# A change to a kernel

A Trainium2 kernel in raw Bass. Each change is traced through the code before it is run; then its result is given, and at the end why.

## The inputs

From the reference program:

~~~python
kernel_name = 'mk_vit_tower_postln_d2_tok_img768_r4_195dc9'
~~~

The reference program's inputs, by name, type and shape:

~~~text
x: float32 [8, 3, 128, 128]
L0_tok_w_patch: float32 [768, 192]
L0_tok_b_patch: float32 [192]
L0_tok_g1: float32 [192]
L0_tok_beta1: float32 [192]
L0_tok_w_qkv: float32 [192, 2304]
L0_tok_w_out: float32 [768, 192]
L0_tok_b_out: float32 [192]
L0_tok_g2: float32 [192]
L0_tok_beta2: float32 [192]
L0_tok_w_ff1: float32 [192, 768]
L0_tok_b_ff1: float32 [768]
L0_tok_w_ff2: float32 [768, 192]
L0_tok_b_ff2: float32 [192]
L0_attn_wq: float32 [4, 192, 192]
L0_attn_wk: float32 [4, 192, 192]
L0_attn_wv: float32 [4, 192, 192]
L0_attn_wo: float32 [4, 192, 192]
L0_attn_w_gate: float32 [192, 768]
L0_attn_w_up: float32 [192, 768]
L0_ffn_v_w: float32 [192]
L0_ffn_v_b: float32 []
L0_ffn_gate_w: float32 [192, 8]
L0_ffn_gate_b: float32 [8]
L0_ffn_w1: float32 [8, 192, 768]
L0_ffn_b1: float32 [8, 768]
L0_ffn_w2: float32 [8, 768, 192]
L0_ffn_b2: float32 [8, 192]
L0_ffn_out_w: float32 [2, 192]
L0_ffn_out_b: float32 [192]
L0_ffn_bk_scale: float32 [192]
L1_attn_log_slope: float32 [12]
L1_attn_Wq: float32 [192, 192]
L1_attn_Wk: float32 [192, 192]
L1_attn_Wv: float32 [192, 192]
L1_attn_Wo: float32 [192, 192]
L1_attn_Wg1: float32 [192, 16]
L1_attn_Wg2: float32 [16, 192]
L1_attn_ln_w: float32 [192]
L1_attn_ln_b: float32 [192]
L1_ffn_moe0_W1: float32 [192, 768]
L1_ffn_moe0_b1: float32 [768]
L1_ffn_moe0_W2: float32 [768, 192]
L1_ffn_moe0_b2: float32 [192]
L1_ffn_A1_W: float32 [5, 192, 768]
L1_ffn_A1_b: float32 [5, 768]
L1_ffn_A2_W: float32 [5, 768, 192]
L1_ffn_A2_b: float32 [5, 192]
L1_ffn_G_W: float32 [6, 192, 2]
L1_ffn_mids: int32 [64]
~~~

## The kernel

This version passes the check below. Parts that the changes do not touch are left out, as marked.

~~~python
from contextlib import ExitStack
import numpy as np
import concourse.bass as bass
from concourse import mybir
F32 = mybir.dt.float32
I32 = mybir.dt.int32
F32R = mybir.dt.float32r
ALU = mybir.AluOpType
ACT = mybir.ActivationFunctionType
AX = mybir.AxisListType
P = 128
B, C, IMG, PATCH = 8, 3, 128, 16
GRID = IMG // PATCH
S = GRID * GRID
T = B * S
NT = T // P
# ... lines 17 to 20 left out
PAIRS = H // 2
# ... lines 22 to 36 left out
def vit_tower(nc, a, out):
    ctx = ExitStack()
    with ctx:
# ... lines 40 to 45 left out
            def take(*dims, rows=P):
                n = int(np.prod(dims))
                v = region[0:rows, at[0]:at[0] + n]
                at[0] += n
                assert at[0] <= region.shape[1], at[0]
                names = ["a", "b", "c", "d", "e"][:len(dims)]
                if len(dims) > 1:
                    v = v.rearrange(f"p ({' '.join(names)}) -> p {' '.join(names)}", **dict(zip(names, dims)))
                return v
            return take
        ps = ctx.enter_context(nc.psum_tensor("ps", [P, 8, 512], F32))
# ... lines 57 to 59 left out
        xT = sb("xT", [P, 2, T])
# ... lines 61 to 69 left out
        parity = sb("parity", [P, 2])
        bc = {n: sb("bc_" + n, [P, D]) for n in
              ("b_patch", "b_out", "b_ff2", "ln_w", "ln_b", "m0_b2")}
        gateb = sb("gateb", [P, EM])
        slopes = sb("slopes", [P, H])
        slope = sb("slope", [P, PAIRS])
        dist = sb("dist", [P, S])
        decay = sb("decay", [P, 8, S])
        front = sb("front", [P, 22960])
        wide_at = nc.sbuf_base
        wide = sb("wide", [P, 9216])
        turned_at = nc.sbuf_base
        turned = sb("turned", [P, 9216])
        take = carve(front)
        wqkv = take(2, 3 * H * DH0)
        wout = take(PAIRS, D)
        wpatch = take(2, C, D)
# ... lines 87 to 93 stand in the diff
        pT0 = take(2, NT, P)
        mx0 = take(2, B)
        take = carve(front[:, 9600:])
        xr = take(C, 1024)
        xpT = take(2 * C, T)
        xq = take(C, GRID, P)
        ffh = carve(front[:, 9600 + PAIRS * T:])(NF, T)
        rawo = carve(front[:, 19600:])(2, EA, 2, PAIRS * DH)
        del take
        take = carve(front)
        kbd = take(B, 4, S)
        kbdB = take(B, 2, S)
        vbd = take(2, NT, PAIRS, 2, 2 * DH + 1)
        qm = take(2, B, 2, S)
        p1 = take(2, PAIRS, 2, S)
        pT1 = take(2, PAIRS, P)
        mx1 = take(2, 2 * PAIRS)
        rc1 = take(2, 2 * PAIRS)
        o1 = take(2, 2, PAIRS, DH)
        oT1 = take(2, T)
        fT = take(EA, 2, T)
# ... lines 115 to 138 left out
        xs = Split(halves[:, xs_at:xs_at + 4 * T], T, True)
        w1x = [Split(halves[:, w_at[k]:w_at[k] + 3 * MLP], MLP) for k in (1, 0)]
        xs0 = Split(halves[:, HALF:HALF + 4 * T], T, True)
        wqkx = Split(halves[:, 0:HALF], 2 * H * DH0)
        wffx = Split(halves[:, HALF + 4 * T:HALF + 4 * T + 3 * MLP], MLP)
# ... lines 144 to 147 left out
        take = carve(front[:, last_at:])
# ... lines 149 to 152 left out
        take = carve(front)
        hT = take(2, NF, T)
        a1w = take(5, 2, MLP)
        a2w = take(5, NF, D)
        take = carve(turned[:, xs_at + 4 * T:])
        km3 = take(2, B, 2, S)
        q3 = take(2, T)
        vbd3 = carve(turned)(B, PAIRS, 2, DH)
        assert B * PAIRS * 2 * DH <= w_at[0] and w_at[0] + 3 * MLP <= xs_at
        take = carve(turned[:, w_at[0]:w_at[0] + 3 * MLP])
        g1T = take(T)
        gate3 = take(2, T)
        takew = carve(wide)
        E3 = takew(2, 4, 4, S), takew(2, 4, 4, S)
        take = carve(turned)
        hc = take(2 * T)
# ... lines 169 to 171 left out
        take = carve(small)
# ... lines 173 to 183 left out
        combT = take(T)
# ... lines 185 to 198 left out
        line = sb("line", [16, 5, T])
        vrow, vrev, frow = line[0:1, 0, :], line[0:1, 1, :], line[0:3, 2, :]
        take = carve(line[0:16, 3:5, :].rearrange("p a b -> p (a b)"))
# ... lines 202 to 210 left out
        names = """wpatch_in rows_in bcast_in wout_in ff_in raw_in rawg_in small_in
# ... lines 212 to 216 left out
            q0_mm k0_mm v0_mm q0_done k0_done v0_done s0_mm sub0 exp0 p0_done t0_mm pT0_done
            pv0_mm oT0_done zeros_made
# ... lines 219 to 255 left out
        def _(sp):
# ... lines 257 to 273 left out
            for g in range(2):
                w = heads_of(a["w_qkv"], 3, g)
                for dst, rows, m in ((wqkv[:, 0], slice(0, P), 3), (wqkv[0:DB, 1], slice(P, D), 3),
                                     (wqkv[DB:P, 1, 0:2 * H * DH0], slice(P, D), 2)):
# ... lines 278 to 321 left out
            for e in range(EM):
# ... lines 323 to 325 left out
                for r0, n, at in ((0, P, slice(0, P)), (P, DB, slice(0, DB)), (P, DB, slice(DB, P))):
# ... lines 327 to 346 left out
        def _(pool):
            steps = [0]
            def link(ins):
                steps[0] += 1
                ins.then_inc(s["pool_step"], 1)
                pool.wait_ge(s["pool_step"], steps[0])
            told = {}
            def tell(ins, name):
                told[name] = told.get(name, 0) + 1
                ins.then_inc(s[name], 1)
                pool.wait_ge(s[name], told[name])
            link(pool.memset(ident[:, :], 0.0))
            tell(pool.affine_select(out=ident[:, :], in_=ident[:, :], compare_op=ALU.not_equal, fill=1.0, base=0,
                                    pattern=[[-1, P]], channel_multiplier=1), "ident_made")
            tell(pool.memset(rowc[:, :], 0.0), "rows_zero")
# ... lines 362 to 364 left out
            for h in range(2):
                r = slice(64 * h, 64 * h + 64)
# ... lines 367 to 378 left out
            tell(pool.memset(a2bc, 0.0), "consts_made")
# ... lines 380 to 382 left out
            tell(pool.memset(wvo3[DB:P, 1, 1, :], 0.0), "pad_made")
# ... lines 384 to 387 left out
            for g in range(3):
                r = slice(32 * g, 32 * g + 32)
# ... lines 390 to 393 left out
            tell(ins, "sel_made")
            lns = [0]
            def rsqrt(g, rows=P, n=2):
                lns[0] += 1
                i = slice(2 * g, 2 * g + n)
                pool.wait_ge(s["var_ready"], lns[0])
                link(pool.tensor_scalar(rstd[0:rows, i], mv[0:rows, i, 1], EPS, None, ALU.add))
                tell(pool.tensor_tensor(rstd[0:rows, i], rstd[0:rows, i], neghalf[0:rows, i], ALU.pow), "rstd_ready")
            def norm():
                rsqrt(0)
                rsqrt(1)
            def add_bias(name, n):
                pool.wait_ge(s["ln_done"], NT * n)
                if n == 1:
                    pool.wait_ge(s["bcast_in"], 6 * 16)
                for i in range(NT):
# ... lines 410 to 421 stand in the diff
                for e in range(EA):
                    ins = pool.tensor_copy(rawo[0:n, c, e].rearrange("p h (a d) -> p h a d", a=PAIRS),
                                           raw[0:n, c, e, 3, :].rearrange("p (a h d) -> p h a d", a=PAIRS, h=2))
            tell(ins, "rawo_done")
            pool.wait_ge(s["k0_mm"], PAIRS)
            link(pool.memset(wT[0][DB:P, 1, :], 0.0))
            tell(pool.memset(wT[1][DB:P, 1, :], 0.0), "pad_made")
            norm()
            add_bias("b_ff2", 2)
            pool.wait_ge(s["h_mm"], NF)
            link(pool.memset(wT[2][DB:P, 1, :], 0.0))
            tell(pool.memset(wT[3][DB:P, 1, :], 0.0), "pad_made")
            link(pool.memset(kbd, 0.0))
            link(pool.memset(kbdB, 0.0))
            link(pool.memset(qm[DB:P, 1], 0.0))
            link(pool.memset(vbd, 0.0))
            for k in range(2):
                for im in range(2):
                    r = slice(64 * im, 64 * im + 64)
# ... lines 441 to 443 left out
            tell(ins, "zeros_made")
            pool.wait_ge(s["decay_exp"], 1)
            for h in range(2):
                r = slice(64 * h, 64 * h + 64)
# ... lines 448 to 451 left out
            tell(ins, "decay_done")
# ... lines 453 to 459 left out
            tell(pool.memset(a1w[DB:P, :, 1, :], 0.0), "pad_made")
# ... lines 461 to 466 left out
            tell(pool.memset(vbd3, 0.0), "zeros_made")
# ... lines 468 to 471 left out
            tell(ins, "bias_added")
            norm()
            pool.wait_ge(s["y_half"], 2)
            tell(pool.memset(hcT, 0.0), "zeros_made")
# ... lines 476 to 480 left out
        def _(act):
            for c in range(C):
                act.wait_ge(s["xr_T"], 2 * c + 2)
                act.activation(patch_out(c, 1), patch_in(c, 1), ACT.Copy).then_inc(s["xpT_act"], 1)
            def weights_high(w, raw_w):
                act.activation(w.high, raw_w[:, 0, 0:w.high.shape[1]], ACT.Copy).then_inc(s["wx_hiA"], 1)
                act.activation(w.both, raw_w[:, 1, 0:w.high.shape[1]], ACT.Copy).then_inc(s["wx_hi"], 1)
            def heads_high(g):
                act.wait_ge(wqkv_in[g], 48)
                act.activation(heads_of(wqkx.high, 2, g), heads_of(wqkv[:, 0], 3, g)[:, 0:2],
                               ACT.Copy).then_inc(s["wx_hiA"], 1)
                act.activation(heads_of(wqkx.both, 2, g), heads_of(wqkv[:, 1], 3, g)[:, 0:2],
                               ACT.Copy).then_inc(s["wx_hi"], 1)
            def tokens_out(n, x, bank, norm=None):
                def out_of(dst, src, c):
                    if norm is None:
                        return act.activation(dst, src, ACT.Copy)
# ... lines 498 to 503 left out
                out_of(x.both, ps[:, bank + 1, :], 1).then_inc(s["xs_hi"], 1)
            heads_high(0)
            def turned_weights(e):
                act.wait_ge(s["wt_mm"], e + 1)
                at0 = WT_BANK[e]
                act.activation(wT[e][:, 0, 0:2 * D], ps[:, at0, 0:2 * D], ACT.Copy)
                act.activation(wT[e][:, 0, 2 * D:3 * D], ps[:, at0 + 1, 0:D], ACT.Copy)
                act.activation(wT[e][0:DB, 1, 2 * D:3 * D], ps[0:DB, at0 + 1, D:2 * D], ACT.Copy)
                act.activation(wguT[e][:, 0, :], ps[:, at0 + 4, 0:2 * D], ACT.Copy).then_inc(s["wt_act"], 1)
            act.wait_ge(s["colc_done"], 1)
            tokens_out(1, xs0, 6, norm=0)
            def exp0(hp):
                act.wait_ge(s["sub0"], hp + 1)
                act.activation(p0[:, hp % 2], p0[:, hp % 2], ACT.Exp, scale=DH0 ** -0.5).then_inc(s["exp0"], 1)
            def pT_out(hp):
                act.wait_ge(s["t0_mm"], hp + 1)
                if hp >= 2:
# ... lines 521 to 536 stand in the diff
                    act.wait_ge(s["pv0_mm"], hp - 1)
                act.activation(v0[:, hp % 2].rearrange("p a b -> p (a b)"), ps[:, 2, :],
                               ACT.Copy).then_inc(s["v0_done"], 1)
            v0_out(0)
            q0_out(0)
            exp0(0)
            for hp in range(PAIRS):
                if hp + 1 < PAIRS:
                    q0_out(hp + 1)
                    v0_out(hp + 1)
                pT_out(hp)
                if hp + 1 < PAIRS:
                    exp0(hp + 1)
                if hp == 0:
                    heads_high(1)
            act.wait_ge(s["ff_in"], 64)
            weights_high(wffx, wff1)
# ... lines 554 to 567 left out
            act.activation(xT[:, 0, :], ps[:, 6, :], ACT.Copy).then_inc(s["xT_act"], 1)
            def k_out(e):
                for c, (r0, n) in enumerate(CH):
# ... lines 571 to 573 left out
                    for g in range(n // 32):
                        r = slice(32 * g, 32 * g + 32)
                        src = ps[DB + 32 * g:DB + 32 * g + 32, 5, :] if c else ps[r, 4, :]
                        ins = act.activation((kbdB if c else kbd)[r, :, g, :],
                                             src.rearrange("p (b j) -> p b j", b=B), ACT.Copy)
                    ins.then_inc(s["qk1_act"], 1)
            def v_out(e):
                for j in range(2):
# ... lines 582 to 584 left out
                    for im in range(2):
                        r = slice(64 * im, 64 * im + 64)
                        ins = act.activation(
                            vbd[r, e % 2, 2 * j:2 * j + 2, :, im, 0:2 * DH],
                            ps[r, 5 + j, 0:2 * D].rearrange("p (m a d) -> p m a d", m=2, a=PAIRS), ACT.Copy)
                    ins.then_inc(s["v1_done"], 1)
            def exp1(n):
                act.wait_ge(s["sub1"], n + 1)
                act.activation(p1[:, n % 2], p1[:, n % 2], ACT.Exp).then_inc(s["exp1"], 1)
            def pT1_out(n):
                act.wait_ge(s["t1_mm"], n + 1)
                if n >= 2:
                    act.wait_ge(s["pv1_mm"], n - 1)
                act.activation(pT1[:, n % 2].rearrange("p (a b) c -> p a (b c)", a=2), ps[:, 0:2, 0:3 * P],
                               ACT.Copy).then_inc(s["pT1_done"], 1)
            act.wait_ge(s["dist_ready"], 2)
            for p in range(PAIRS):
                ins = act.activation(decay[:, p, :], dist[:, :], ACT.Exp, scale=slope[:, p:p + 1])
            ins.then_inc(s["decay_exp"], 1)
            def w1_high(e):
                act.wait_ge(w1_in[e % NSLOT], 48 * (e // NSLOT + 1))
                if e >= 2:
# ... lines 607 to 613 stand in the diff
            N1 = NT * EA
            for n in range(N1 + 2):
                e, t = divmod(n, NT)
                if t == 0 and 0 < n < NT * EA:
                    v_out(e)
                    exp1(n)
                if t == NT - 1 and e < EA - 1:
                    k_out(e + 1)
                if n < NT * EA:
                    pT1_out(n)
                if t < NT - 1 and n + 1 < NT * EA:
                    exp1(n + 1)
                if t == 1 and e >= 1:
                    act.wait_ge(s["wo1_mm"], 2 * e - 1)
                    act.activation(fT[:, e - 1, 0, :], ps[:, 2, :], ACT.Copy).then_inc(s["fT_act"], 1)
                if n in (N1 - 3, N1 - 2):
# ... lines 630 to 633 left out
                act.activation(gsb[:, i, :], ps[:, 3 + i, 0:D], ACT.Silu).then_inc(s["silu_done"], 1)
            tokens_out(4, xs, 0)
            act.wait_ge(s["lg_sub"], 1)
            act.activation(lg, lg, ACT.Exp).then_inc(s["lg_exp"], 1)
            for e in range(EM):
                if e >= 2:
                    act.wait_ge(s["y_mm"], e - 1)
                hidden(hT[:, e % 2], R_MOE + NF * e, ACT.Gelu_apprx_tanh)
                if e + 2 < EM:
                    w1_high(e + 2)
                if e == EM - 2:
                    act.wait_ge(s["s3_in"], 16 * 20)
                    act.wait_ge(s["w1_lo"], EM)
                    weights_high(w3x, wqk3)
            act.activation(spare[:, :], neghalf[:, 0:1], ACT.Silu)
            act.wait_ge(s["m0_in"], 64)
# ... lines 650 to 656 stand in the diff
                    r = slice(64 * h, 64 * h + 64)
                    ins = act.activation(vbd3[r, 4 * j:4 * j + 4, :, h, :],
                                         ps[r, 4 + j, 0:4 * PAIRS * DH].rearrange("p (b a d) -> p b a d", b=4, a=PAIRS),
                                         ACT.Silu)
                ins.then_inc(s["v3_done"], 1)
            def keys(c, n, bank):
                for h in range(2):
                    ins = act.activation(km3[0:n, c, :, h, :], ps[0:n, bank, :].rearrange("p (b j) -> p b j", b=B),
                                         ACT.Silu, scale=parity[0:n, h:h + 1])
                return ins
            act.wait_ge(s["gate1_mm"], 1)
            keys(1, DB, 3).then_inc(s["q3_done"], 1)
            act.wait_ge(s["q3_mm"], 1)
            act.activation(q3[:, 0, :], ps[:, 0, :], ACT.Silu).then_inc(s["q3_done"], 1)
            act.wait_ge(s["q3_mm"], 2)
            keys(0, P, 1).then_inc(s["q3_done"], 1)
# ... lines 673 to 680 left out
            for k in range(2):
                act.wait_ge(s["hc_mm"], k + 1)
                act.activation(hc[:, k * T:(k + 1) * T], ps[:, 6 + k, :], ACT.Gelu).then_inc(s["hc_done"], 1)
# ... lines 684 to 695 left out
        def _(dve):
            steps = [0]
            def link(ins):
                steps[0] += 1
                ins.then_inc(s["dve_step"], 1)
                dve.wait_ge(s["dve_step"], steps[0])
# ... lines 702 to 714 left out
            def weights_low(w, raw_w, n):
                k = w.high.shape[1]
                dve.wait_ge(s["wx_hiA"], n)
                dve.tensor_tensor(w.low, raw_w[:, 0, 0:k], w.high.bitcast(F32), ALU.subtract)
                dve.wait_ge(s["wx_hi"], n)
                dve.tensor_tensor(w.both[DB:P], raw_w[DB:P, 1, 0:k], w.both[DB:P].bitcast(F32),
                                  ALU.subtract).then_inc(s["wx_lo"], 1)
            def tokens_low(x, n):
                dve.wait_ge(s["xs_hiA"], n)
                dve.wait_ge(s["xT_dve"], TURN_OF[n])
                dve.tensor_tensor(x.low, xT[:, 0, :], x.high.bitcast(F32), ALU.subtract)
                dve.wait_ge(s["xs_hi"], n)
                dve.tensor_tensor(x.lowB, xT[:, 1, :], x.both.bitcast(F32),
                                  ALU.subtract).then_inc(s["xs_lo"], 1)
            def heads_low(g):
                dve.wait_ge(s["wx_hiA"], g + 1)
                dve.tensor_tensor(heads_of(wqkx.low, 2, g), heads_of(wqkv[:, 0], 3, g)[:, 0:2],
                                  heads_of(wqkx.high.bitcast(F32), 2, g), ALU.subtract)
                dve.wait_ge(s["wx_hi"], g + 1)
                dve.tensor_tensor(heads_of(wqkx.both[DB:P], 2, g), heads_of(wqkv[DB:P, 1], 3, g)[:, 0:2],
                                  heads_of(wqkx.both[DB:P].bitcast(F32), 2, g), ALU.subtract).then_inc(s["wx_lo"], 1)
# ... lines 736 to 747 left out
            def centre(src, dst, g, rows=P, n=2, done="ln_done"):
                deviation()
                for i in range(2 * g, 2 * g + n):
                    dve.tensor_scalar(dst(i), src(i), mv[0:rows, i, 0:1], rstd[0:rows, i:i + 1],
                                      ALU.subtract, ALU.mult).then_inc(s[done], 1)
# ... lines 753 to 755 left out
            for j in range(2):
                dve.wait_ge(s["patch_mm"], j + 1)
                ins = dve.tensor_tensor(tok[:, 2 * j:2 * j + 2, :], ps[:, 4 + 2 * j:6 + 2 * j, 0:D],
                                        bc["b_patch"][:, :].unsqueeze(1).to_broadcast([P, 2, D]), ALU.add)
                link(ins)
                moments(of(tok), j)
            centre(of(tok), of(xn), 0)
            dve.wait_ge(s["colc_mm"], 1)
            dve.tensor_copy(colc[:, 0:NROWS], ps[:, 1, 0:NROWS]).then_inc(s["colc_done"], 1)
            centre(of(tok), of(xn), 1)
            heads_low(0)
            def turned_weights(e):
                dve.wait_ge(s["wt_mm"], e + 1)
                at0 = WT_BANK[e]
                dve.tensor_copy(wT[e][0:DB, 1, 0:2 * D], ps[0:DB, at0 + 2, 0:2 * D])
                dve.tensor_copy(woT[e][0:96, :, :], ps[0:96, at0 + 3, 0:2 * D].rearrange("p (a b) -> p a b", a=2))
                r = slice(DB * (e % 2), DB * (e % 2) + DB)
                dve.tensor_copy(wguT[e - e % 2][r, 1, :], ps[r, at0 + 5, 0:2 * D]).then_inc(s["wt_dve"], 1)
            dve.wait_ge(s["xT_mm"], 1)
# ... lines 775 to 794 stand in the diff
                link(dve.tensor_reduce(mx0[:, 1, :], p0[:, k], AX.X, ALU.add))
                link(dve.reciprocal(mx0[:, 1, :], mx0[:, 1, :]))
                dve.tensor_tensor(p0[:, k], p0[:, k], mx0[:, 1, :].unsqueeze(2).to_broadcast([P, B, S]),
                                  ALU.mult).then_inc(s["p0_done"], 1)
            def out0(hp):
# ... lines 800 to 811 stand in the diff
                    softmax0_out(hp + 1)
                if hp == 0:
                    heads_low(1)
            toks = [0]
            def residual(branch, g):
                toks[0] += 1
                dve.wait_ge(s["tok_mm"], toks[0])
                dve.tensor_tensor(tok[:, 2 * g:2 * g + 2, :], tok[:, 2 * g:2 * g + 2, :], branch,
                                  ALU.add).then_inc(s["tok_done"], 1)
                dve.wait_ge(s["tok_done"], toks[0])
            dve.wait_ge(s["bcast_in"], 6 * 16)
            for h in range(2):
                r = slice(64 * h, 64 * h + 64)
                ins = dve.tensor_copy(slope[r, :], slopes[r, :].rearrange("p (a h) -> p h a", h=2)[:, h])
            ins.then_inc(s["dist_ready"], 1)
            weights_low(wffx, wff1, 3)
            dve.wait_ge(s["bias_added"], 1)
# ... lines 829 to 858 left out
            def softmax1_in(n):
# ... lines 860 to 864 left out
                for m in range(2):
                    ins = dve.scalar_tensor_tensor(
                        p1[:, k, :, m, :], ps[:, 3 + 2 * k + m, 0:PAIRS * S].rearrange("p (a j) -> p a j", a=PAIRS),
                        DH ** -0.5, causal[:, :].unsqueeze(1).to_broadcast([P, PAIRS, S]), ALU.mult, ALU.add)
                ins.then_inc(s["s1_read"], 1)
                dve.wait_ge(s["s1_read"], n + 1)
                link(dve.tensor_reduce(mx1[:, k, :], pk, AX.X, ALU.max))
                dve.tensor_tensor(pk, pk, mx1[:, k, :].unsqueeze(2).to_broadcast([P, 2 * PAIRS, S]),
                                  ALU.subtract).then_inc(s["sub1"], 1)
            def out1(n):
                k = n % 2
                dve.wait_ge(s["pv1_mm"], n + 1)
                if n >= 2:
                    dve.wait_ge(s["ot1_mm"], n - 1)
                o = ps[:, 7, 0:PAIRS * 2 * (2 * DH + 1)].rearrange("p (a m d) -> p m a d", a=PAIRS, m=2)
                rk = rc1[:, k, :].rearrange("p (m a) -> p m a", m=2)
                link(dve.reciprocal(rk, o[:, :, :, 2 * DH]))
                for h in range(2):
                    r = slice(64 * h, 64 * h + 64)
                    ins = dve.tensor_tensor(o1[r, k], o[r, :, :, h * DH:(h + 1) * DH],
                                            rk[r].unsqueeze(3).to_broadcast([64, 2, PAIRS, DH]), ALU.mult)
                ins.then_inc(s["o1_done"], 1)
            def oT_out(q):
                dve.wait_ge(s["ot1_mm"], 2 * q + 2)
                if q % 2 == 0 and q >= 2:
                    dve.wait_ge(s["wo1_mm"], q)
                at = 256 * (q % 2)
# ... lines 892 to 898 stand in the diff
                dve.tensor_tensor(w.low, w1s[:, e % NSLOT, 0], w.high.bitcast(F32), ALU.subtract)
                dve.tensor_tensor(w.both[DB:P], w1s[DB:P, e % NSLOT, 1], w.both[DB:P].bitcast(F32),
                                  ALU.subtract).then_inc(s["w1_lo"], 1)
            q_out(0)
            softmax1_in(0)
            N1 = EA * NT
            for n in range(N1 + 3):
                e, t = divmod(n, NT)
                if t == 0 and 0 < n < N1:
                    softmax1_in(n)
                    out1(n - 1)
                if t < NT - 1 and n + 1 < N1:
                    softmax1_in(n + 1)
                elif t == NT - 1 and e < EA - 1:
                    q_out(e + 1)
                if 1 <= n <= N1 and (t > 0 or n == N1):
# ... lines 915 to 917 left out
                elif t == 2 and e >= 1:
# ... lines 919 to 922 left out
                    r = slice(DB * ((e - 1) % 2), DB * ((e - 1) % 2) + DB)
# ... lines 924 to 949 left out
            gb = gateb[:, :].unsqueeze(1).to_broadcast([P, NT, EM])
            link(dve.tensor_tensor(lg, ps[:, 5, 0:NT * EM].rearrange("p (a b) -> p a b", a=NT), gb, ALU.add))
            link(dve.tensor_reduce(lmx, lg, AX.X, ALU.max))
            dve.tensor_tensor(lg, lg, lmx.unsqueeze(2).to_broadcast([P, NT, EM]),
                              ALU.subtract).then_inc(s["lg_sub"], 1)
            dve.wait_ge(s["lg_exp"], 1)
            link(dve.tensor_reduce(lmx, lg, AX.X, ALU.add))
            link(dve.reciprocal(lmx, lmx))
            link(dve.tensor_tensor(pr, lg, lmx.unsqueeze(2).to_broadcast([P, NT, EM]), ALU.mult))
            for i in range(NT):
                mine = pr[:, i, :].unsqueeze(2).to_broadcast([P, EM, EM])
                other = pr[:, i, :].unsqueeze(1).to_broadcast([P, EM, EM])
# ... lines 962 to 968 left out
            link(dve.tensor_reduce(comb, cmp, AX.X, ALU.add))
            link(dve.scalar_tensor_tensor(comb, comb, 1.5, pr, ALU.is_lt, ALU.mult))
            link(dve.tensor_reduce(lmx, comb, AX.X, ALU.add))
            link(dve.reciprocal(lmx, lmx))
            dve.tensor_tensor(comb, comb, lmx.unsqueeze(2).to_broadcast([P, NT, EM]),
# ... lines 974 to 988 left out
            def features():
# ... lines 990 to 992 left out
                dve.tensor_tensor(chG[:, 0, :], chG[:, 0, :], chA[0:8], ALU.subtract)
# ... lines 994 to 1048 left out
            def decayed(g, q, r):
# ... lines 1050 to 1052 left out
                return dve.tensor_tensor(E3[g][:, q, r], src, fade[:, q, r].unsqueeze(2).to_broadcast([P, 2, 4, S]),
                                         ALU.mult)
            for g in range(2):
                dve.wait_ge(s["e3_mm"], g + 1)
                decayed(g, slice(0, 2), 0)
                decayed(g, slice(0, 2), 1)
                ins = decayed(g, 0, slice(2, 4))
                ins.then_inc(s["e3_done"], 1)
            dve.wait_ge(s["gate3_done"], 1)
            for g in range(2):
                dve.wait_ge(s["pv3_mm"], g + 1)
                at = slice(4 * S * g, 4 * S * (g + 1))
# ... lines 1065 to 1069 left out
            def scaled(g):
                for i in (2 * g, 2 * g + 1):
                    ins = dve.scalar_tensor_tensor(tok[:, i, :], branch(i), mv[:, i, 0:1], bc["ln_w"][:, :],
                                                   ALU.subtract, ALU.mult)
# ... lines 1074 to 1105 left out
            for c, (r0, n) in enumerate(CH):
                for q in range(2):
                    ins = dve.tensor_tensor(xg[:, c, q, :].rearrange("p (i b) -> p i b", i=NCLS),
                                            xT[:, c, :].rearrange("p (b n) -> p n b", n=S)[:, 0:NCLS, :],
                                            gwc[:, c, :, q:q + 1].to_broadcast([P, NCLS, B]), ALU.mult)
# ... lines 1111 to 1115 left out
            link(dve.tensor_tensor(cls_s, cls_l[:, 0, :], cls_l[:, 1, :], ALU.max))
            dve.tensor_tensor(cls_l, cls_l, cls_s.unsqueeze(1).to_broadcast([P, 2, NC]),
                              ALU.subtract).then_inc(s["cl_sub"], 1)
            dve.wait_ge(s["cl_exp"], 1)
            link(dve.tensor_tensor(cls_s, cls_l[:, 0, :], cls_l[:, 1, :], ALU.add))
            link(dve.reciprocal(cls_s, cls_s))
            link(dve.tensor_tensor(cls_l, cls_l, cls_s.unsqueeze(1).to_broadcast([P, 2, NC]), ALU.mult))
            dve.tensor_tensor(cls_m[:, 0, :], cls_l[:, 0, :], cls_l[:, 1, :], ALU.is_gt)
            link(dve.tensor_tensor(cls_m[:, 1, :], cls_l[:, 1, :], cls_l[:, 0, :], ALU.is_gt))
            dve.wait_ge(s["sel_made"], 1)
            def chosen(rows, k, q):
                return dve.tensor_tensor(selm[rows, k, :, 0:2 * B], sel[rows, k, :, 0:2 * B],
                                         cls_m[rows, q, :].rearrange("p (k n) -> p k n", k=3), ALU.mult)
            chosen(slice(0, 96), 0, 1)
            chosen(slice(96, P), 0, 0)
            chosen(slice(0, P), 1, 0).then_inc(s["selm_done"], 1)
# ... lines 1132 to 1138 stand in the diff
                dve.tensor_copy(hcT[:, f0:f0 + nf, 3:5, 0:3 * B].rearrange("p f r (k b) -> p f r k b", k=3),
                                h[:, :, 0:3, 0:2 * B].rearrange("p f k (r b) -> p f r k b", r=2))
                dve.tensor_copy(hcT[:, f0:f0 + nf, 0:3, 0:B],
                                h[:, :, 3, 0:3 * B].rearrange("p f (k b) -> p f k b", k=3))
            for j in range(2):
                last = ps[:, 7, 2 * P + 96 * j:2 * P + 96 * j + 96].rearrange("p (g n) -> p g n", g=3)[:, :, 0:3 * B]
                ins = dve.tensor_copy(hcT[:, j:NF:2, 0:3, B:2 * B], last.rearrange("p g (k b) -> p g k b", k=3))
            ins.then_inc(s["hct_done"], 1)
            dve.wait_ge(s["yc_mm"], 1)
            dve.tensor_tensor(yc[:, 0, :], ps[:, 2, 0:D], a2bc[:, 0, :], ALU.add)
            dve.tensor_tensor(yc[0:96, 1, :], ps[0:96, 2, D:2 * D], a2bc[0:96, 1, :],
                              ALU.add).then_inc(s["yc_done"], 1)
            def finish(g):
                dve.wait_ge(s["y_half"], 2 + g + 1)
                link(dve.tensor_tensor(tok2[:, g], tok2[:, g], ps[:, 4 + g, 0:2 * D], ALU.add))
                moments(of(tok), g)
# ... lines 1155 to 1161 left out
        def _(pe):
            def mm(o, l, r, start, stop):
                return pe.matmul(o, l, r, start=start, stop=stop)
# ... lines 1165 to 1179 left out
            def patches(c, tiles):
                pe.wait_ge(s["xpT_dve"], c + 1)
                pe.wait_ge(s["xpT_act"], c + 1)
                for i in tiles:
                    for ph in range(2):
                        ins = mm(ps[:, 4 + i, 0:D], xpT[:, 2 * c + ph, i * P:(i + 1) * P], wpatch[:, ph, c, :],
# ... lines 1186 to 1202 left out
            def turn_weights(e):
# ... lines 1204 to 1210 left out
                for oc, (o0, on) in enumerate(CH):
# ... lines 1212 to 1217 left out
                    for m in range(2):
# ... lines 1219 to 1223 left out
                        else:
                            ins = mm(ps[DB:P, at0 + 5, at:at + on], tail, ident[0:on, 0:on], True, True)
                ins.then_inc(s["wt_mm"], 1)
            def turn_tokens(x, n, normed=None, bank=6, twice=False, halves=None):
                for i in range(NT):
# ... lines 1229 to 1234 left out
                    if twice:
                        ins = mm(ps[DB:P, bank + 1, i * P:(i + 1) * P], x[:, i, P:D], ident[:, :], True, True)
# ... lines 1237 to 1243 left out
            def split_product(o, w, n, x, turn=0):
                if turn:
                    pe.wait_ge(s["xs_hi"], turn)
                mm(o, w.high[:, n], x.high, True, False)
                mm(o, w.low[:, n], x.high, False, False)
                mm(o, w.both[:, n], x.both, False, False)
                if turn:
                    pe.wait_ge(s["xs_lo"], turn)
                mm(o, w.high[:, n], x.low, False, False)
                return mm(o, w.both[:, n], x.lowB, False, True)
            def values_in0(hp):
# ... lines 1255 to 1258 left out
                for i in range(NT):
                    for c, (r0, n) in enumerate(CH):
                        ins = mm(ps[:, 2, i * P:(i + 1) * P], xT[:, c, i * P:(i + 1) * P], wqkv[:, c, at:at + P],
                                 c == 0, c == 1)
                ins.then_inc(s["v0_mm"], 1)
            def project0(hp):
                pe.wait_ge(s["wx_lo"], hp // 3 + 1)
                for m, (made, read) in enumerate((("q0_mm", "q0_done"), ("k0_mm", "k0_done"))):
                    if hp >= 1:
                        pe.wait_ge(s[read], hp)
                    at = m * H * DH0 + hp * P
                    split_product(ps[:, m, :], wqkx, slice(at, at + P), xs0,
                                  turn=int(hp == 0 and m == 0)).then_inc(s[made], 1)
            def scores0(hp):
                k = hp % 2
                pe.wait_ge(s["q0_done"], hp + 1)
# ... lines 1275 to 1283 stand in the diff
                pe.wait_ge(s["p0_done"], hp + 1)
                if hp >= 1:
                    pe.wait_ge(s["pT0_done"], hp)
                for i in range(NT):
                    ins = tr(ps[:, 5, i * P:(i + 1) * P], p0[:, k, 2 * i:2 * i + 2, :].rearrange("p b j -> p (b j)"))
                ins.then_inc(s["t0_mm"], 1)
            def values0(hp):
                k = hp % 2
                pe.wait_ge(s["pT0_done"], hp + 1)
                pe.wait_ge(s["v0_done"], hp + 1)
                if hp >= 1:
# ... lines 1295 to 1304 stand in the diff
            project0(0)
            scores0(0)
            def joined0(k, i):
                return mm(ps[:, (i + 2) % NT, 0:D], oT0[:, k, i * P:(i + 1) * P], wout[:, k, :], k == 0, k == PAIRS - 1)
            for hp in range(PAIRS - 1):
                project0(hp + 1)
                values_in0(hp + 1)
                turn0(hp)
                scores0(hp + 1)
                values0(hp)
            pe.wait_ge(s["wout_in"], 16)
            pe.wait_ge(s["v0_done"], PAIRS)
# ... lines 1317 to 1324 stand in the diff
                joined0(PAIRS - 2, i)
            values0(PAIRS - 1)
            for i in range(2, NT):
                joined0(PAIRS - 2, i)
            pe.wait_ge(s["oT0_done"], PAIRS)
            for i in range(NT):
                ins = joined0(PAIRS - 1, i)
                if i % 2:
                    ins.then_inc(s["tok_mm"], 1)
            pe.wait_ge(s["tok_done"], 1)
            turn_weights(0)
            pe.wait_ge(s["tok_done"], 2)
            turn_tokens(xn, 2, 2, bank=0, twice=True)
            turn_weights(1)
            xT_ready(2)
            jobs = [0]
            def up(w, x, tiles=range(NF), turn=0):
                for f in tiles:
                    if jobs[0] >= 4:
                        pe.wait_ge(s["h_act"], jobs[0] - 3)
                    split_product(ps[:, jobs[0] % 4, :], w, slice(f * P, (f + 1) * P), x,
                                  turn if f == 0 else 0).then_inc(s["h_mm"], 1)
                    jobs[0] += 1
            def down(h, w, bank, halves=False, tiles=range(NT)):
                for i in tiles:
                    for f in range(NF):
                        ins = mm(two_t(bank, i), h[:, f, i * P:(i + 1) * P], w[:, f, :], f == 0, f == NF - 1)
# ... lines 1352 to 1362 left out
            for i in range(NT):
                for f in range(NF):
                    ins = mm(two_t(6, i), ffh[:, f, i * P:(i + 1) * P], wff2[:, f, :], f == 0, f == NF - 1)
# ... lines 1366 to 1376 left out
            def project1(e):
                for x in range(3):
                    if x == 2 and e >= 1:
                        pe.wait_ge(s["s1_read"], NT * e)
                    for k, (k0, kn) in enumerate(CH):
                        ins = mm(ps[:, 3 + x, :], wT[e][:, k, x * P:(x + 1) * P], xT[:, k, :], k == 0, k == 1)
                    ins.then_inc(s["qk1_mm"], 1)
            def values_in(e):
                for j in range(2):
                    for m in range(2):
                        i = 2 * j + m
                        for k, (k0, kn) in enumerate(CH):
                            ins = mm(ps[:, 5 + j, m * D:m * D + D], xT[:, k, i * P:(i + 1) * P],
                                     wT[e][:, k, 2 * D:3 * D], k == 0, k == 1)
                    ins.then_inc(s["v1_mm"], 1)
            def scores1(n):
# ... lines 1393 to 1400 left out
                for m in range(2):
                    b, bank = 2 * t + m, 3 + 2 * (n % 2) + m
                    mm(ps[:, bank, 0:4 * S], qm[:, 0, b].rearrange("p h i -> p (h i)"),
                       kbd[:, b].rearrange("p a j -> p (a j)"), True, True)
                    ins = mm(ps[:, bank, 4 * S:6 * S], qm[:, 1, b].rearrange("p h i -> p (h i)"),
# ... lines 1406 to 1414 left out
            def values1(n):
# ... lines 1416 to 1421 left out
                for p in range(PAIRS):
                    ins = mm(ps[:, 7, p * w:(p + 1) * w], pT1[:, n % 2, p, :],
# ... lines 1424 to 1426 left out
                pe.wait_ge(s["o1_done"], n + 1)
                if n % 2 == 0 and n >= 2:
                    pe.wait_ge(s["ot1_done"], n // 2)
                if n % NT == 0 and n >= NT:
                    pe.wait_ge(s["fT_dve"], n // NT)
                for m in range(2):
                    at = (2 * (n % 2) + m) * P
                    ins = tr(ps[0:96, 2, at:at + P], o1[:, n % 2, m].rearrange("p a d -> p (a d)"))
                ins.then_inc(s["ot1_mm"], 1)
            def join(e, c):
                if c == 0:
                    pe.wait_ge(s["ot1_done"], 2 * e + 2)
                else:
                    pe.wait_ge(s["fT_act"], e + 1)
                r0, n = CH[c]
                at = DB * (e % 2) if c else 0
# ... lines 1443 to 1449 stand in the diff
                             e == 0 and c == 0, e == EA - 2 and c == 1)
                return ins
            project1(0)
            N1 = EA * NT
            for n in range(N1):
                e, t = divmod(n, NT)
                if t == 0:
                    scores1(n)
                    values_in(e)
                    if n >= 1:
                        values1(n - 1)
                        turn_o(n - 2)
                    scores1(n + 1)
                else:
                    if t < NT - 1:
                        scores1(n + 1)
# ... lines 1466 to 1499 left out
            def gates():
                pe.wait_ge(s["small_in"], 16 * 17)
                for c in range(2):
                    ins = mm(ps[0:1, 4, :], vw[:, c, :], xT[:, c, :], c == 0, c == 1)
                ins.then_inc(s["v_mm"], 1)
                for i in range(NT):
                    for c in range(2):
                        ins = mm(ps[:, 5, i * EM:(i + 1) * EM], xT[:, c, i * P:(i + 1) * P], gw[:, c, :],
                                 c == 0, c == 1)
                ins.then_inc(s["lg_mm"], 1)
            for e in range(EM + 1):
# ... lines 1511 to 1521 left out
                if e == EM - 1:
                    pe.wait_ge(s["chF_in"], 32)
                    pe.wait_ge(s["y_done"], EM - 2)
                    for i in range(NT):
                        mm(two_t(6, i), combT[0:EM, i * P:(i + 1) * P], b2m[0:EM], True, False)
                        ins = mm(two_t(6, i), frow[:, i * P:(i + 1) * P], ow3[0:3], False, True)
# ... lines 1528 to 1543 left out
            for b in range(B):
                for c in range(2):
                    wv = wvo3[:, 0, c, :].rearrange("p (a h d) -> p h a d", a=PAIRS, h=2)
                    for h in range(2):
                        at = b % 4 * PAIRS * DH
                        ins = mm(ps[64 * h:64 * h + 64, 4 + b // 4, at:at + PAIRS * DH],
# ... lines 1550 to 1553 left out
            split_product(ps[0:DB + 16, 3, :], w3x, slice(2 * P + DB, 2 * D + 16), xs, 4).then_inc(s["gate1_mm"], 1)
            split_product(ps[:, 0, :], w3x, slice(0, P), xs).then_inc(s["q3_mm"], 1)
            split_product(ps[:, 1, :], w3x, slice(P, 2 * P), xs).then_inc(s["q3_mm"], 1)
            split_product(ps[0:DB, 2, :], w3x, slice(2 * P, 2 * P + DB), xs).then_inc(s["q3_mm"], 1)
            pe.wait_ge(s["gate1_done"], 1)
            for c, (r0, n) in enumerate(CH):
                ins = mm(ps[0:n, 6 + c, :], wg2[DB:DB + 16, r0:r0 + n], g1T[DB:DB + 16], True, True)
            ins.then_inc(s["gate3_mm"], 1)
            pe.wait_ge(s["q3_done"], 4)
            for g in range(2):
# ... lines 1564 to 1566 left out
                for b in range(4):
                    for p in range(PAIRS):
                        q, r = divmod(p, 4)
                        k = slice(32 * r, 32 * r + 32)
                        at = (4 * q + b) * S
                        ins = mm(ps[:, 4 * g + r, at:at + S], km3[k, q, 4 * g + b].rearrange("p h j -> p (h j)"),
# ... lines 1573 to 1575 left out
            for g in range(2):
                pe.wait_ge(s["e3_done"], g + 1)
                for b in range(4):
                    for p in range(PAIRS):
                        q, r = divmod(p, 4)
                        ins = mm(ps[32 * r:32 * r + 32, 2 * g + q, b * S:(b + 1) * S],
                                 vbd3[:, 4 * g + b, p].rearrange("p h d -> p (h d)"), E3[g][:, q, r, b], True, True)
                ins.then_inc(s["pv3_mm"], 1)
            for i in range(NT):
                pe.wait_ge(s["og_done"], i // 2 + 1)
                for k, (k0, kn) in enumerate(CH):
                    ins = mm(two_t(4, i), xT[:, k, i * P:(i + 1) * P], wvo3[:, 1, k, :], k == 0, k == 1)
# ... lines 1588 to 1595 left out
            def class_hidden(cols, k, at, tiles):
                for c in range(2):
                    for g, x, f in tiles:
                        ins = mm(ps[32 * g:32 * g + 32, 6 + k, at:at + cols], xc[:, c, x, :],
# ... lines 1600 to 1605 left out
            for c, (r0, n) in enumerate(CH):
                ins = mm(ps[:, 4, 0:2 * NC], ones, xg[:, c].rearrange("p q n -> p (q n)"), c == 0, c == 1)
# ... lines 1608 to 1619 left out
            for f in range(NF):
                for x in range(4):
                    mm(ps[32 * x:32 * x + 32, 2, 0:D], hcT[:, f, x, :], a2w[:, x, f, :], f == 0, f == NF - 1)
            for j in range(2):
                for g in range(3):
                    ins = mm(ps[32 * g:32 * g + 32, 2, D:2 * D], hcT[:, 2 * g + j, 4, :], a2w[:, 4, 2 * g + j, :],
# ... lines 1626 to 1634 left out
            mm(rows, selm[:, 0].rearrange("p k n -> p (k n)"), yc[:, 0, :], True, False)
            mm(rows, selm[0:96, 1].rearrange("p k n -> p (k n)"), yc[0:96, 1, :], False, False)
            for c, (r0, n) in enumerate(CH):
                ins = mm(ps[0:96, 3, r0:r0 + n], xc[0:n, c, 0:3, :].rearrange("p k n -> p (k n)"), ident[0:n, 0:n],
# ... lines 1639 to 1671 left out
~~~

## The check

Each version is built for the chip and then run in the instruction-level simulator with its race detector on. The run must end, and the outputs must be finite and agree with the reference within bounds. A version can fail by a data race, a semaphore race, a deadlock, NaN or inf, wrong values, a read of memory that it has not written, or a refusal by the build. The simulator fills memory that was never written with NaN and refuses most reads of bytes that still belong to an earlier tile.

## Change 1, to the kernel above

~~~diff
--- before.py
+++ after.py
@@ -87,7 +87,7 @@
         wff1 = take(2, MLP)
         wff2 = take(NF, D)
         oT0 = take(PAIRS, T)
-        qbd = take(2, B, 2, S)
+        qT0 = take(2, T)
         kT0 = take(2, T)
         v0 = take(2, NT, P)
         p0 = take(2, B, S)
@@ -410,12 +410,6 @@
                     ins = pool.tensor_tensor(tok[:, i, :], tok[:, i, :], bc[name][:, :], ALU.add)
                 tell(ins, "bias_added")
             norm()
-            for k in range(2):
-                for h in range(2):
-                    ins = pool.memset(qbd[64 * h:64 * h + 64, k, :, 1 - h, :], 0.0)
-                    if (k, h) != (1, 1):
-                        link(ins)
-            tell(ins, "zeros_made")
             add_bias("b_out", 1)
             pool.wait_ge(s["raw_in"], 16 * 8)
             for c, (r0, n) in enumerate(CH):
@@ -521,16 +515,13 @@
                     act.wait_ge(s["pv0_mm"], hp - 1)
                 act.activation(pT0[:, hp % 2].rearrange("p a b -> p (a b)"), ps[:, 5, :],
                                ACT.Copy).then_inc(s["pT0_done"], 1)
-            act.wait_ge(s["zeros_made"], 1)
             def q0_out(hp):
                 act.wait_ge(s["q0_mm"], hp + 1)
                 if hp >= 2:
                     act.wait_ge(s["s0_mm"], hp - 1)
-                for h in range(2):
-                    r = slice(64 * h, 64 * h + 64)
-                    ins = act.activation(qbd[r, hp % 2, :, h, :],
-                                         ps[r, 0, :].rearrange("p (b i) -> p b i", b=B), ACT.Copy)
-                ins.then_inc(s["q0_done"], 1)
+                act.activation(qT0[:, hp % 2, :], ps[:, 0, :], ACT.Copy).then_inc(s["q0_done"], 1)
+                act.wait_ge(s["k0_mm"], hp + 1)
+                act.activation(kT0[:, hp % 2, :], ps[:, 1, :], ACT.Copy).then_inc(s["k0_done"], 1)
             def v0_out(hp):
                 act.wait_ge(s["v0_mm"], hp + 1)
                 if hp >= 2:
@@ -607,7 +598,7 @@
                     act.wait_ge(s["h_mm"], NF * e)
                 act.activation(w1x[e % 2].high, w1s[:, e % NSLOT, 0], ACT.Copy)
                 act.activation(w1x[e % 2].both, w1s[:, e % NSLOT, 1], ACT.Copy).then_inc(s["w1_hi"], 1)
-            act.wait_ge(s["zeros_made"], 2)
+            act.wait_ge(s["zeros_made"], 1)
             k_out(0)
             v_out(0)
             exp1(0)
@@ -650,7 +641,7 @@
             act.wait_ge(s["y_half"], 2)
             weights_high(wm0x, m0w1)
             tokens_out(5, xs, 0)
-            act.wait_ge(s["zeros_made"], 3)
+            act.wait_ge(s["zeros_made"], 2)
             for j in range(2):
                 act.wait_ge(s["v3_mm"], j + 1)
                 for h in range(2):
@@ -775,20 +766,16 @@
             dve.tensor_scalar(xT[:, 1, :], ps[:, 7, :], col(R_LNB), col(R_LNB + 1),
                               ALU.mult, ALU.add).then_inc(s["xT_dve"], 1)
             tokens_low(xs0, 1)
-            def k0_out(hp):
-                dve.wait_ge(s["k0_mm"], hp + 1)
-                if hp >= 2:
-                    dve.wait_ge(s["s0_mm"], hp - 1)
-                dve.tensor_copy(kT0[:, hp % 2, :], ps[:, 1, :]).then_inc(s["k0_done"], 1)
             def softmax0_in(hp):
                 k = hp % 2
                 dve.wait_ge(s["s0_mm"], hp + 1)
                 if hp >= 2:
                     dve.wait_ge(s["t0_mm"], hp - 1)
-                sc = ps[:, 3 + k, :].rearrange("p (b j) -> p b j", b=B)
-                link(dve.tensor_reduce(mx0[:, 0, :], sc, AX.X, ALU.max))
-                dve.tensor_tensor(p0[:, k], sc, mx0[:, 0, :].unsqueeze(2).to_broadcast([P, B, S]),
-                                  ALU.subtract).then_inc(s["sub0"], 1)
+                sc = ps[:, 3:5, 4 * S * k:4 * S * (k + 1)].rearrange("p h (b j) -> p h b j", b=4)
+                mx = mx0[:, 0, :].rearrange("p (h b) -> p h b", h=2)
+                link(dve.tensor_reduce(mx, sc, AX.X, ALU.max))
+                dve.tensor_tensor(p0[:, k].rearrange("p (h b) j -> p h b j", h=2), sc,
+                                  mx.unsqueeze(3).to_broadcast([P, 2, 4, S]), ALU.subtract).then_inc(s["sub0"], 1)
             def softmax0_out(hp):
                 k = hp % 2
                 dve.wait_ge(s["exp0"], hp + 1)
@@ -800,12 +787,10 @@
                 dve.wait_ge(s["pv0_mm"], hp + 1)
                 dve.tensor_copy(oT0[:, hp, :].rearrange("p (t m i) -> p m t i", t=NT, m=2),
                                 ps[:, 6:8, 0:NT * S].rearrange("p m (t i) -> p m t i", t=NT)).then_inc(s["oT0_done"], 1)
-            k0_out(0)
             softmax0_in(0)
             softmax0_out(0)
             for hp in range(PAIRS):
                 if hp + 1 < PAIRS:
-                    k0_out(hp + 1)
                     softmax0_in(hp + 1)
                 out0(hp)
                 if hp + 1 < PAIRS:
@@ -892,7 +877,7 @@
                 dve.tensor_copy(
                     oT1[0:96, :, at:at + 256].rearrange("p h (m i) -> p h m i", m=4),
                     ps[0:96, 2, :].rearrange("p (m h i) -> p h m i", m=4, h=2)).then_inc(s["ot1_done"], 1)
-            dve.wait_ge(s["zeros_made"], 2)
+            dve.wait_ge(s["zeros_made"], 1)
             def w1_low(e):
                 dve.wait_ge(s["w1_hi"], e + 1)
                 w = w1x[e % 2]
@@ -1132,7 +1117,7 @@
             dve.wait_ge(s["bcast_in"], 6 * 16)
             link(dve.tensor_tensor(tok[:, :, :], xn[:, :, :],
                                    bc["m0_b2"][:, :].unsqueeze(1).to_broadcast([P, NT, D]), ALU.add))
-            dve.wait_ge(s["zeros_made"], 4)
+            dve.wait_ge(s["zeros_made"], 3)
             dve.wait_ge(s["hct_mm"], 1)
             for bank, f0, nf in ((6, 0, 4), (7, 4, 2)):
                 h = ps[:, bank, 0:nf * P].rearrange("p (f x n) -> p f x n", f=nf, x=4)
@@ -1275,9 +1260,13 @@
                 pe.wait_ge(s["k0_done"], hp + 1)
                 if hp >= 2:
                     pe.wait_ge(s["sub0"], hp - 1)
-                for b in range(B):
-                    ins = mm(ps[:, 3 + k, b * S:(b + 1) * S], qbd[:, k, b].rearrange("p h i -> p (h i)"),
-                             kT0[:, k, b * S:(b + 1) * S], True, True)
+                for y in range(4):
+                    for g in range(2):
+                        b = 4 * (y // 2) + 2 * g + y % 2
+                        for h in range(2):
+                            r = slice(64 * h, 64 * h + 64)
+                            ins = mm(ps[64 * g:64 * g + 64, 3 + h, (4 * k + y) * S:(4 * k + y + 1) * S],
+                                     qT0[r, k, b * S:(b + 1) * S], kT0[r, k, b * S:(b + 1) * S], True, True)
                 ins.then_inc(s["s0_mm"], 1)
             def turn0(hp):
                 k = hp % 2
@@ -1295,10 +1284,11 @@
                     pe.wait_ge(s["oT0_done"], hp)
                 for b in range(B):
                     r = slice(64 * (b % 2), 64 * (b % 2) + 64)
+                    g = b // 2 % 2
                     for h in range(2):
                         ins = mm(ps[64 * h:64 * h + 64, 6 + b % 2, b // 2 * S:(b // 2 + 1) * S],
                                  v0[r, k, b // 2, 64 * h:64 * h + 64],
-                                 pT0[r, k, b // 2, 64 * h:64 * h + 64], True, True)
+                                 pT0[r, k, 2 * h + b // 4, 64 * g:64 * g + 64], True, True)
                 ins.then_inc(s["pv0_mm"], 1)
             pe.wait_ge(s["pad_made"], 1)
             values_in0(0)
@@ -1317,8 +1307,11 @@
             pe.wait_ge(s["sub0"], PAIRS - 1)
             pe.wait_ge(s["oT0_done"], PAIRS - 2)
             for k in range(PAIRS - 2):
-                for i in range(NT):
+                for i in (0, 2, 3):
                     joined0(k, i)
+            pe.wait_ge(s["sub0"], PAIRS)
+            for k in range(PAIRS - 2):
+                joined0(k, 1)
             turn0(PAIRS - 1)
             pe.wait_ge(s["oT0_done"], PAIRS - 1)
             for i in range(2):
@@ -1443,7 +1436,7 @@
                 for h in range(2):
                     ins = mm(ps[at:at + n, 2, :], woT[e][0:96, h, r0:r0 + n], oT1[0:96, h, :], h == 0, h == 1)
                 ins.then_inc(s["wo1_mm"], 1)
-            pe.wait_ge(s["zeros_made"], 2)
+            pe.wait_ge(s["zeros_made"], 1)
             def gate_up(i, chunks):
                 for e, c in chunks:
                     ins = mm(ps[:, 3 + i, 0:2 * D], fT[:, e, c, i * P:(i + 1) * P], wguT[e][:, c, :],
~~~

### Trace

1. The diff in order:
 - `qbd` (2048 columns) becomes `qT0` (1024), so `kT0`, `v0`, `p0`, `pT0` and `mx0` move down in `front`.
 - Pool loses the `qbd` memsets and one `zeros_made` tell.
 - ACT loses `wait_ge(zeros_made, 1)`. `q0_out` now copies bank 0 to `qT0` and bank 1 to `kT0`.
 - The remaining `zeros_made` waits drop by one on ACT, DVE and PE.
 - DVE loses `k0_out`. `softmax0_in` reads banks 3 and 4, in half k.
 - `scores0` issues 16 matmuls of 64x64. `values0` re-indexes `pT0`.
 - `joined0` for tile 1 (bank 3) is split off behind `sub0 >= PAIRS`.

2. Layout of `front`. Each pair takes 128 columns of `H*DH0`, so with PAIRS = 6 that is 768. With D = 192: wqkv 4608, wout to 5760, wpatch to 6912, wff1 to 8448, wff2 to 9600, oT0 to 12672. Now qT0 ends at 13696, kT0 at 14720, v0 at 15744, p0 at 16768, pT0 at 17792, mx0 at 17808. The old end was 18832, so space shrinks. Overlays: xr 9600..12672, xpT ..15744, xq ..18816, ffh 12672..15744.

3. Does the moved `v0` hit xpT or ffh while either is live? `v0_out(0)` waits for `v0_mm`, which `values_in0(0)` raises behind the patch matmuls that read xpT. The Trainium skill's TensorE page says matmuls start and complete in program order, so those reads are over. ffh is filled from `h_mm` products that PE issues after the last `values0`, so the last reader of `v0` is finished. `p0`, `pT0` and `mx0` in the xq area are first written after `s0_mm` or `t0_mm`, which follow PE's waits on `xpT_dve` and `xpT_act`. The move is ordered on the printed lines. Overlays on unprinted lines cannot be traced.

4. `zeros_made`. Pool's tells are now 1 (vbd and kbd), 2 (vbd3), 3 (hcT). ACT waits 1 then 2, DVE 1 then 3, PE 1. Each matches its old target minus one, and `told` counts by itself. The removed ACT wait protected only the `qbd` zeros; no printed line reads `qbd` any more. Any unprinted wait is not considered.

5. ACT and PE around q and k. hp = 0: PE raises `q0_mm` = 1, then `k0_mm` = 1 with no wait between them. ACT copies bank 0 while PE writes bank 1, which are different banks. hp = 1: PE waits `q0_done >= 1` before bank 0 and `k0_done >= 1` before bank 1. hp = 2: ACT rewrites slot 0 after `s0_mm >= 1`, placed before both copies, so it also guards `kT0`. hp = 5: `s0_mm >= 4`, raised earlier by `scores0(3)`.
 Is there a cycle? ACT's `q0_out(hp+1)` needs `project0(hp+1)`, whose waits are on the earlier pair's copies and on `wx_lo`, and `v0_out(hp+1)` needs `values_in0(hp+1)`, issued before `turn0(hp)`. None is found.

6. Do `scores0(1)` writes collide with DVE's `softmax0_in(0)`? Both k halves now share banks 3 and 4, and `scores0` waits for `sub0` only from hp = 2, and then for hp-1. The skill's PSUM page makes disjoint columns of a bank no protection. PE order is `project0(1)`, `values_in0(1)`, `turn0(0)`, `scores0(1)`. `turn0(0)` contains `pe.wait_ge(s["p0_done"], hp + 1)`, and `p0_done` = 1 comes after `exp0`, which follows `sub0`, the last bank 3/4 read of pair 0. For hp = 3 the same wait is `p0_done >= 3` in `turn0(2)`. While DVE reads pair hp+1, PE writes only banks 6 and 7, 0 and 1, 2, and then stops at `p0_done`. So it closes.

7. First use of bank 4 is now `scores0(0)` rather than `scores0(1)`. Earlier, bank 4 held patches, read by DVE into `tok` under `link`. `project0(0)` waits for `xs_lo`, raised by DVE later in its order, and `q0_done` covers ACT's earlier work. The bank is free.

8. Tail. `joined0` uses bank `(i + 2) % NT`: i = 0, 2, 3 go to banks 2, 0, 1, and i = 1 to bank 3. Bank 2 is covered by `v0_done >= 6`; banks 0 and 1 by `q0_done` and `k0_done >= 6` in `scores0(5)`. Bank 3 is read by `softmax0_in(5)`, and the added `sub0 >= 6` precedes its first write. DVE reaches that in loop trip hp = 4 on `s0_mm >= 6` and `t0_mm >= 4`, both already issued, so the wait ends. Bank 4 is untouched until `turn_weights`, after `tok_done`. Each tile still accumulates k = 0..5 in order with `start` at k = 0 only.

9. Row tiles. With h choosing operand rows 64h and bank 3+h, the two row tiles never share a bank; g picks only the column half, partitions 64g. The skill's PSUM page faults different row tiles in one bank, and this avoids it. All groups are single matmuls with start, so clearing written-bits loses no data, the other half included. Operands start at partitions 0 or 64, as tile positions require, and lhsT and rhs share rows.

10. Values. y = 0..3 gives b = 0, 1, 4, 5 for g = 0 and 2, 3, 6, 7 for g = 1, covering all eight. A score lies at partition 64g+i, bank 3+h, column (4k+y)*64+j. `sc` is [P,2,4,64], the max is [P,2,4] into eight columns of `mx0`, and p0 index is 4h+y. All 128 partitions are written, so no NaN is read. Sums over j in `softmax0_out` stay per index.

11. `turn0` takes indices 2i and 2i+1: block 2h + y//2, partition 64*(y%2)+j, column 64g+i. For batch b: y//2 = b//4, y%2 = b%2, g = b//2 % 2. The read `pT0[r, k, 2 * h + b // 4, 64 * g:64 * g + 64]` agrees. b = 6, h = 1: block 3, partitions 0..63, columns 64..127, and `scores0` has b = 6 at y = 2, g = 1. b = 3, h = 0: block 0, partitions 64..127, columns 64..127, with y = 1, g = 1. `v0` uses the same rows, tile b//2, so contraction over j matches, and the output address is unchanged.

12. Same-engine hazards on DVE: the max is linked before its use, and the next rewrite of `mx0[:, 0]` follows a wait on `exp0`, which depends on the subtract. Removing `k0_out` removes no wait that another operation needs, since `s0_mm` implies `k0_mm`.

13. The riskiest new access is the sharing of banks 3 and 4 by consecutive pairs, closed by `pe.wait_ge(s["p0_done"], hp + 1)` in `turn0`, with `sub0 >= PAIRS` for bank 3 at the tail. No fault stands, so the expected outcome is a pass; what remains open is unprinted waits and overlays.

Verdict before the run: it passes the check (chance of passing: 90 in 100).

### Result

The version passed the check. It also gave the right result on a Trainium2 chip.

## Why change 1 passed

A near version failed with a data race:

~~~text
PsumBankConflict: PSUM bank conflict (core 0): PE WRITE(ps) and the earlier DVE READ(ps) both use PSUM bank 3, partitions 0-31, and nothing orders them: the earlier instruction is DVE instruction #62 and engine PE is only synchronized with DVE instructions through #61.
Prior Instruction I-1081 : DVE TensorReduce wait:S[t0_mm]>=4 out=[dt.float32@front_set+17792:[[22960, 128], [1, 8]]] in=[dt.float32@ps_set+1792:[[4096, 128], [512, 2], [64, 4], [1, 64]]] op=AluOpType.max axis=AxisListType.X  update:S[dve_step]++1
[cut]
~~~

From that version to this one:

~~~diff
--- before.py
+++ after.py
@@ -1308,6 +1308,9 @@
             pe.wait_ge(s["oT0_done"], PAIRS - 2)
             for k in range(PAIRS - 2):
-                for i in range(NT):
+                for i in (0, 2, 3):
                     joined0(k, i)
+            pe.wait_ge(s["sub0"], PAIRS)
+            for k in range(PAIRS - 2):
+                joined0(k, 1)
             turn0(PAIRS - 1)
             pe.wait_ge(s["oT0_done"], PAIRS - 1)
~~~

The easiest place to break was the tail of the attention loop. Scores of one pair now lie in both banks 3 and 4, so `softmax0_in(PAIRS - 1)` reads bank 3, columns 256 to 511. `joined0(k, 1)` writes that bank, since `(i + 2) % NT` is 3 for `i` = 1. The added `pe.wait_ge(s["sub0"], PAIRS)` stands before its first write. `sub0` is raised by the subtract, which follows the linked reduction, so both DVE reads of the last pair are complete.

Of the signals that DVE raises, the near version waits there only for `sub0` >= `PAIRS - 1` and `oT0_done` >= `PAIRS - 2`. Its message shows the unordered read: `TensorReduce` with `S[t0_mm]>=4`, from column 1792 = 3*512 + 256, which is `softmax0_in(5)`. PE is synchronized only through DVE #61, and the read is #62. The PE write is not named; likely it is the first `joined0(0, 1)`. Its columns, 0 to 191, are disjoint from those read. The deciding rule, stated by the message and by the Trainium skill's PSUM page, goes by bank and 32-partition quadrant, so this does not help.

Inside the loop, `pe.wait_ge(s["p0_done"], hp + 1)` in `turn0` orders each DVE read before the next pair's scores. Different row tiles write different banks, `3 + h`, and the `pT0` index in `values0` follows the new batch placement.

The trace in hindsight. The forecast was right. Steps 6 and 8 decided it: the first closes the sharing of banks 3 and 4 in the loop, the second closes bank 3 at the tail by `sub0` >= 6, the line that the near version lacks. Steps 9 to 11 rightly close row tiles, score placement and the `pT0` index. The message's `front` offset 17792 agrees with step 2's start of `mx0`. Steps 2, 3, 4 and 7 leaned partly on left-out dimensions, overlays, waits or bank readers, and step 8 on the left-out banks of `turn_weights`. The pass shows no simulator fault there, and the chip run gave the right result.

To carry over. When a change spreads a buffer over two PSUM banks that used to alternate, check every later writer of each bank, the loop's tail included, for a wait on the last read, even where the columns are disjoint.
